# A change to a kernel

A Trainium2 kernel in Tile. Each change is traced through the code before it is run; then its result is given, and at the end why.

## The inputs

From the reference program:

~~~python
kernel_name = 'mk_gnn_ffn_d4_gnn_r16_f70b1a'
~~~

The reference program's inputs, by name, type and shape:

~~~text
x: float32 [3125, 256]
src: int32 [103125]
dst: int32 [103125]
edge_attr_64: float32 [103125, 64]
edge_type_8: int32 [103125]
edge_weight: float32 [103125]
node_type_4: int32 [3125]
L0_gnn_w: float32 [256, 256]
L0_gnn_b: float32 [256]
L0_ffn_sW1: float32 [256, 256]
L0_ffn_sb1: float32 [256]
L0_ffn_sW2: float32 [256, 128]
L0_ffn_sb2: float32 [128]
L0_ffn_sW3: float32 [128, 256]
L0_ffn_sb3: float32 [256]
L0_ffn_eW1: float32 [4, 256, 128]
L0_ffn_eb1: float32 [4, 128]
L0_ffn_eW2: float32 [4, 128, 64]
L0_ffn_eb2: float32 [4, 64]
L0_ffn_eW3: float32 [4, 64, 256]
L0_ffn_eb3: float32 [4, 256]
L0_ffn_gW: float32 [256, 4]
L0_ffn_gb: float32 [4]
L1_gnn_k_linears: float32 [4, 256, 256]
L1_gnn_q_linears: float32 [4, 256, 256]
L1_gnn_v_linears: float32 [4, 256, 256]
L1_gnn_a_linears: float32 [4, 256, 256]
L1_gnn_relation_att: float32 [8, 4, 64, 64]
L1_gnn_relation_msg: float32 [8, 4, 64, 64]
L1_gnn_relation_pri: float32 [8, 4]
L1_gnn_skip: float32 [4]
L1_ffn_gamma: float32 [256]
L1_ffn_beta: float32 [256]
L1_ffn_Wr: float32 [256, 8]
L1_ffn_br: float32 [8]
L1_ffn_W1: float32 [8, 256, 512]
L1_ffn_b1: float32 [8, 512]
L1_ffn_W2: float32 [8, 512, 256]
L1_ffn_b2: float32 [8, 256]
L2_gnn_Wq: float32 [256, 256]
L2_gnn_Wk: float32 [256, 256]
L2_gnn_Wv: float32 [256, 256]
L2_gnn_W1: float32 [64, 256]
L2_gnn_b1: float32 [256]
L2_gnn_W2: float32 [256, 8]
L2_gnn_b2: float32 [8]
L2_gnn_Wo: float32 [256, 256]
L2_gnn_bo: float32 [256]
L2_ffn_Wr: float32 [256, 8]
L2_ffn_br: float32 [8]
L2_ffn_ln_g: float32 [8, 256]
L2_ffn_ln_b: float32 [8, 256]
L2_ffn_W1: float32 [8, 256, 1024]
L2_ffn_b1: float32 [8, 1024]
L2_ffn_W2: float32 [8, 1024, 256]
L2_ffn_b2: float32 [8, 256]
L3_gnn_W: float32 [256, 256]
L3_gnn_a_src: float32 [256]
L3_gnn_a_dst: float32 [256]
L3_gnn_bias: float32 [256]
L3_ffn_Wr: float32 [256, 8]
L3_ffn_br: float32 [8]
L3_ffn_W1: float32 [8, 256, 256]
L3_ffn_b1: float32 [8, 256]
L3_ffn_g1: float32 [8, 256]
L3_ffn_be1: float32 [8, 256]
L3_ffn_m1: float32 [8, 256]
L3_ffn_v1: float32 [8, 256]
L3_ffn_W2: float32 [8, 256, 256]
L3_ffn_b2: float32 [8, 256]
L3_ffn_g2: float32 [8, 256]
L3_ffn_be2: float32 [8, 256]
L3_ffn_m2: float32 [8, 256]
L3_ffn_v2: float32 [8, 256]
L3_ffn_Wo: float32 [8, 256, 256]
L3_ffn_bo: float32 [8, 256]
~~~

## The kernel

This version passes the check below. Parts that the changes do not touch are left out, as marked.

~~~python
from contextlib import ExitStack
import concourse.bass as bass
import concourse.tile as tile
from concourse import mybir
from concourse.masks import make_identity
F = mybir.dt.float32
I32 = mybir.dt.int32
U32 = mybir.dt.uint32
AF = mybir.ActivationFunctionType
OP = mybir.AluOpType
AX = mybir.AxisListType
PSUM = bass.MemoryType.PSUM
DRAM = bass.MemoryType.DRAM
P = 128
N, NT = 3125, 25
NP = NT * P
E, ET = 103125, 808
EP = ET * P
C = 8
NCH = ET // C
D = 256
GROUPS = [list(range(t, min(t + 4, NT))) for t in range(0, NT, 4)]
SUM_TABLES = 4
SOFTMAX_TABLES = 8
BIG = 1e30
SKIPPED = 1 << 20
CAPS = [
    67, 44, 42, 40, 39, 38, 37, 36, 36, 35, 34, 34, 33, 33, 32, 31, 31, 30, 30, 29, 28, 27, 26, 25, 22,
]
OFFS = [sum(CAPS[:i]) for i in range(NT)]
# ... lines 31 to 36 stand in the diff
        self.tc, self.nc, self.a, self.out = tc, tc.nc, a, out
        nc = self.nc
        keep = self.keep = ctx.enter_context(tc.tile_pool(name="keep", bufs=1))
        self.x = keep.tile([P, NT, D], F, name="x")
        for g in GROUPS:
            t0, n = g[0], len(g)
            nc.sync.dma_start(
                self.x[:, t0 : t0 + n, :],
                a["x"][t0 * P : (t0 + n) * P].rearrange("(t p) d -> p t d", p=P),
            )
        self.ident = keep.tile([P, P], F, name="ident")
        make_identity(nc, self.ident)
        self.before = keep.tile([P, P], F, name="before")
        nc.gpsimd.memset(self.before, 1.0)
        nc.gpsimd.affine_select(
            out=self.before, in_=self.before, compare_op=OP.is_gt, fill=0.0, base=0,
            pattern=[[-1, P]], channel_multiplier=1,
        )
        self.order_i = keep.tile([P, NT], I32, name="order_i")
        self.start_i = keep.tile([P, NT], I32, name="start_i")
        self.count = keep.tile([P, NT], F, name="count")
        self.type_f = keep.tile([P, NT], F, name="type_f")
# ... lines 59 to 67 stand in the diff
        nc.vector.memset(self.ones, 1.0)
        self.eps5 = keep.tile([P, 1], F, name="eps5")
        nc.vector.memset(self.eps5, 1e-5)
        self.iota8 = keep.tile([P, 8], F, name="iota8")
        nc.gpsimd.iota(
            self.iota8, pattern=[[1, 8]], base=0, channel_multiplier=0,
            allow_small_or_imprecise_dtypes=True,
        )
    def load_edges(self, pool):
        nc, a = self.nc, self.a
        self.src_i = pool.tile([P, ET], I32, name="src_i")
# ... lines 79 to 85 left out
    def row_of_all(self, pool, vector, name):
        t = pool.tile([P, vector.shape[0]], F, name=name)
        self.nc.sync.dma_start(t, vector.partition_broadcast(P))
        return t
# ... lines 90 to 93 left out
    def matrix(self, pool, w, name, **kw):
        t = pool.tile([P, w.shape[0] // P, w.shape[1]], F, name=name, **kw)
        self.nc.sync.dma_start(t, w.rearrange("(c p) m -> p c m", p=P))
        return t
# ... lines 98 to 102 left out
    def layernorm(self, pool, src, name):
        nc = self.nc
        mv = pool.tile([P, NT, 2], F, name=name + "_mv")
        for t in range(NT):
            st = pool.tile([P, 6], F, name="ln_st", bufs=4)
            nc.vector.bn_stats(st, src[:, t, :])
            nc.vector.bn_aggr(mv[:, t, :], st)
        rs = pool.tile([P, NT], F, name=name + "_rs")
        nc.scalar.activation(rs, mv[:, :, 1], AF.Sqrt, bias=self.eps5)
        nc.vector.reciprocal(rs, rs)
        z = pool.tile([P, NT, D], F, name=name)
        for t in range(NT):
            nc.vector.tensor_scalar(
                z[:, t, :], src[:, t, :], mv[:, t, 0:1], rs[:, t : t + 1],
                op0=OP.subtract, op1=OP.mult,
            )
        return z
    def transposed(self, psum, rows, n):
        ps = psum.tile([P, 2, 512], F, name="tp")
# ... lines 122 to 127 left out
    def groups_transposed(self, pool, psum, z, name, scale=None, shift=None):
        nc, out = self.nc, []
        for g in GROUPS:
            n = len(g) * P
            ps = self.transposed(psum, lambda j: z[:, g[j], :], len(g))
            zt = pool.tile([P, 2, 512], F, name=f"{name}{g[0]}")
            if scale is None:
                nc.scalar.copy(zt[:, :, :n], ps[:, :, :n])
            else:
                for c in range(2):
                    nc.vector.tensor_scalar(
                        zt[:, c, :n], ps[:, c, :n], scale[:, c, :], shift[:, c, :],
                        op0=OP.mult, op1=OP.add,
                    )
            out.append(zt)
        return out
    def mm(self, ps, pairs):
        for i, (lhsT, rhs) in enumerate(pairs):
            self.nc.tensor.matmul(ps, lhsT, rhs, start=i == 0, stop=i == len(pairs) - 1)
# ... lines 147 to 150 left out
        ps = psum.tile([P, NT, 8], F, name="router", bufs=1)
        for g, zt in zip(GROUPS, zT):
# ... lines 153 to 165 left out
        nc.vector.tensor_reduce(m, s, axis=AX.X, op=OP.max)
# ... lines 167 to 170 left out
        nc.vector.tensor_reduce(m, s, axis=AX.X, op=OP.add)
        nc.vector.reciprocal(m, m)
        nc.vector.tensor_tensor(s, s, m.unsqueeze(2).to_broadcast([P, NT, n_out]), op=OP.mult)
# ... lines 174 to 176 left out
        at = pool.tile([P, NT, 8], U32, name="top_i")
# ... lines 178 to 202 left out
    def gather(self, pool, name, table, index):
        t = pool.tile([P, table.shape[1]], F, name=name)
        self.nc.gpsimd.indirect_dma_start(
            out=t, out_offset=None, in_=table,
            in_offset=bass.IndirectOffsetOnAxis(ap=index, axis=0),
        )
        return t
# ... lines 210 to 215 left out
    def repeated(self, pool, rows, col_f, ch):
        nc = self.nc
        cnt = pool.tile([P, C], F, name="rep_cnt")
        for c in range(C):
            scr = pool.tile([P, P], F, name="rep_scr")
            nc.vector.scalar_tensor_tensor(
                scr, rows[:, c * P : (c + 1) * P], col_f[:, ch * C + c : ch * C + c + 1],
                self.before, op0=OP.is_equal, op1=OP.mult, accum_out=cnt[:, c : c + 1],
# ... lines 224 to 226 left out
    def first_dst_chunk(self, pool, ch):
        cs = slice(ch * C, (ch + 1) * C)
        rows = self.edge_rows(pool, "dst", ch)
        rep = self.repeated(pool, rows, self.dst_f, ch)
# ... lines 231 to 237 stand in the diff
            pool = ctx.enter_context(tc.tile_pool(name="g0", bufs=1))
            dram = ctx.enter_context(tc.tile_pool(name="g0_dram", bufs=1, space=DRAM))
            table = dram.tile([NP, D], F, name="g0_table")
            sums = [dram.tile([NP + P, D], F, name=f"g0_sum{k}") for k in range(SUM_TABLES)]
            w_col = pool.tile([P, ET], F, name="w_col")
            nc.sync.dma_start(w_col, a["w_col"])
            b_all = self.row_of_all(pool, a["L0_gnn_b"], "g0_b")
            dinv = pool.tile([P, NT], F, name="dinv")
            spare = pool.tile([P, 1], F, name="spare")
            nc.gpsimd.iota(
                spare, pattern=[[0, 1]], base=NP, channel_multiplier=1,
                allow_small_or_imprecise_dtypes=True,
            )
            with ExitStack() as sub:
                sp = sub.enter_context(tc.tile_pool(name="g0_s", bufs=1))
                deg_in = sub.enter_context(tc.tile_pool(name="g0_d", bufs=3))
                psum = sub.enter_context(tc.tile_pool(name="g0_p", bufs=2, space=PSUM))
                zero = sp.tile([P, NT, D], F, name="g0_zero")
                nc.vector.memset(zero, 0.0)
# ... lines 257 to 307 stand in the diff
                for g, zt in zip(GROUPS, zT):
                    rows = deg_in.tile([P, 4, D], F, name="g0_rows")
                    for j, t in enumerate(g):
                        cols = slice(j * P, (j + 1) * P)
                        ps = psum.tile([P, D], F, name="g0_h")
                        self.mm(ps, [(zt[:, c, cols], w[:, c, :]) for c in range(2)])
                        nc.vector.tensor_scalar(
                            rows[:, j, :], ps, dinv[:, t : t + 1], None, op0=OP.mult
                        )
                    nc.sync.dma_start(
                        table[g[0] * P : (g[0] + len(g)) * P].rearrange("(t p) d -> p t d", p=P),
                        rows[:, : len(g), :],
                    )
# ... lines 321 to 327 stand in the diff
                    rep = self.repeated(wp, rows, self.src_f, ch)
                    gap = wp.tile([P, C], F, name="gap")
                    nc.vector.tensor_scalar(
                        gap, self.src_f[:, cs], spare, -1.0, op0=OP.subtract, op1=OP.mult
                    )
                    nc.vector.tensor_tensor(gap, gap, rep, op=OP.mult)
                    to = wp.tile([P, C], I32, name="to")
                    nc.vector.tensor_tensor(to, gap, self.src_f[:, cs], op=OP.add)
                    for c in range(C):
                        t = ch * C + c
                        msg = self.gather(wp, "msg", table, self.dst_i[:, t : t + 1])
                        same = wp.tile([P, P], F, name="same")
                        nc.vector.tensor_scalar(
                            same, rows[:, c * P : (c + 1) * P], self.src_f[:, t : t + 1],
                            w_col[:, t : t + 1], op0=OP.is_equal, op1=OP.mult,
                        )
                        ps = psum.tile([P, D], F, name="g0_u")
                        nc.tensor.matmul(ps, same, msg, start=True, stop=True)
                        u = wp.tile([P, D], F, name="u")
                        nc.scalar.copy(u, ps)
                        nc.gpsimd.indirect_dma_start(
                            out=sums[t % SUM_TABLES],
# ... lines 350 to 360 stand in the diff
                    n = len(g)
                    parts = []
                    for k, s in enumerate(sums):
                        part = wp.tile([P, 4, D], F, name=f"part{k}")
                        nc.sync.dma_start(
                            part[:, :n, :],
                            s[g[0] * P : (g[0] + n) * P].rearrange("(t p) d -> p t d", p=P),
                        )
                        parts.append(part[:, :n, :])
# ... lines 370 to 393 left out
    def edge_softmax(self, heads, q, q_idx, kv, kv_idx, tables, scale=None, more=None):
# ... lines 395 to 470 left out
        rows = pool.tile([P, 4, SOFTMAX_TABLES, width], F, name="joined")
# ... lines 472 to 477 left out
    def join_softmax(self, pool, tables, heads, g):
        nc, n, hd = self.nc, len(g), D // heads
        width, kt = heads * (hd + 1), SOFTMAX_TABLES
        rows = self.load_rows(pool, tables, g, width + heads)
# ... lines 482 to 491 left out
        for k in range(kt):
# ... lines 493 to 496 left out
            if k:
                nc.vector.tensor_tensor(
                    rows[:, :, 0, :width], rows[:, :, 0, :width], rows[:, :, k, :width], op=OP.add
                )
        v = rows[:, :, 0, :width].rearrange("p t (h d) -> p t h d", h=heads)
        den = most
        nc.vector.tensor_scalar(den, v[:, :, :, hd], 1e-20, None, op0=OP.max)
        nc.vector.reciprocal(den, den)
        agg = pool.tile([P, 4, D], F, name="j_agg")[:, :n, :]
        nc.vector.tensor_tensor(
            agg.rearrange("p t (h d) -> p t h d", h=heads), v[:, :, :, :hd],
# ... lines 508 to 514 stand in the diff
            wp = ctx.enter_context(tc.tile_pool(name="f0_w", bufs=3))
            psum = ctx.enter_context(tc.tile_pool(name="f0_p", bufs=2, space=PSUM))
            ps_t = ctx.enter_context(tc.tile_pool(name="f0_t", bufs=1, space=PSUM))
            n_exp = 4
            s1 = self.matrix(pool, a["L0_ffn_sW1"], "s1")
            s2 = self.matrix(pool, a["L0_ffn_sW2"], "s2")
            s3 = self.matrix(pool, a["L0_ffn_sW3"], "s3")
# ... lines 522 to 524 left out
            e1 = [self.matrix(pool, a["L0_ffn_eW1"][e], f"e1_{e}") for e in range(n_exp)]
# ... lines 526 to 533 left out
            zT = self.groups_transposed(pool, ps_t, z, "zT")
# ... lines 535 to 598 left out
    def gnn1_any(self):
        nc, tc, a = self.nc, self.tc, self.a
        heads, hd, n_rel = 4, 64, 8
        width = heads * (hd + 1)
        with ExitStack() as ctx:
# ... lines 604 to 631 left out
            with ExitStack() as sub:
# ... lines 633 to 635 left out
                ps_t = sub.enter_context(tc.tile_pool(name="g1_tp", bufs=1, space=PSUM))
# ... lines 637 to 679 left out
                    zt = wp.tile([P, 2, 512], F, name="zt")
# ... lines 681 to 763 left out
        wp = ctx.enter_context(tc.tile_pool(name=name + "_hw", bufs=2))
        psum = ctx.enter_context(tc.tile_pool(name=name + "_hp", bufs=2, space=PSUM))
# ... lines 766 to 789 left out
    def ffn1_dense(self):
        tc, a = self.tc, self.a
        with ExitStack() as ctx:
            pool = ctx.enter_context(tc.tile_pool(name="f1", bufs=1))
            ps_t = ctx.enter_context(tc.tile_pool(name="f1_t", bufs=1, space=PSUM))
# ... lines 795 to 798 left out
            with tc.tile_pool(name="f1_z", bufs=1) as zp:
# ... lines 800 to 809 left out
        heads, hd = 8, 32
# ... lines 811 to 906 left out
    def ffn2_dense(self):
        nc, tc, a = self.nc, self.tc, self.a
        with ExitStack() as ctx:
            pool = ctx.enter_context(tc.tile_pool(name="f2", bufs=1))
            ps_t = ctx.enter_context(tc.tile_pool(name="f2_t", bufs=1, space=PSUM))
# ... lines 912 to 915 left out
            with tc.tile_pool(name="f2_z", bufs=1) as zp:
# ... lines 917 to 942 left out
            hs = pool.tile([P, NT, D + 2], F, name="hs")
# ... lines 944 to 1049 left out
                        acc = wp.tile([P, D + 1], F, name="acc")
# ... lines 1051 to 1069 left out
    def ffn3_dense(self):
        nc, tc, a = self.nc, self.tc, self.a
        n_exp = 8
        with ExitStack() as ctx:
# ... lines 1074 to 1077 left out
            ps_t = ctx.enter_context(tc.tile_pool(name="f3_t", bufs=1, space=PSUM))
# ... lines 1079 to 1093 left out
            with tc.tile_pool(name="f3_z", bufs=1) as zp:
# ... lines 1095 to 1126 left out
    def plan(self, ctx):
        nc, tc, a = self.nc, self.tc, self.a
        dram = ctx.enter_context(tc.tile_pool(name="plan_dram", bufs=1, space=DRAM))
        pool = ctx.enter_context(tc.tile_pool(name="plan", bufs=1))
        psum = ctx.enter_context(tc.tile_pool(name="plan_p", bufs=1, space=PSUM))
# ... lines 1132 to 1138 stand in the diff
            after = pool.tile([P, ET], I32, name="after")
            nc.sync.dma_start(here, a["dst"].rearrange("(p e) -> p e", p=P))
            nc.vector.memset(after[:, ET - 1 :], SKIPPED)
            nc.sync.dma_start(
                after[: P - 1], a["dst"][1 : (P - 1) * ET + 1].rearrange("(p e) -> p e", e=ET)
            )
            nc.sync.dma_start(
                after[P - 1 :, : ET - 1], a["dst"][(P - 1) * ET + 1 :].unsqueeze(0)
# ... lines 1147 to 1152 left out
            last = pool.tile([P, ET], I32, name="last")
            nc.sync.dma_start(last, a["dst_col"][P - 1].partition_broadcast(P))
            node = pool.tile([P, NT], F, name="node")
            nc.gpsimd.iota(
                node, pattern=[[P, NT]], base=0, channel_multiplier=1,
                allow_small_or_imprecise_dtypes=True,
# ... lines 1159 to 1190 left out
                ps = psum.tile([P, P], F, name="turned")
# ... lines 1192 to 1200 left out
            end = psum.tile([P, P], F, name="turned")[:, :NT]
# ... lines 1202 to 1251 left out
            for t, k in enumerate(CAPS):
                nc.vector.memset(cap[:, t : t + 1], float(k))
            nc.vector.scalar_tensor_tensor(
                cap, self.count, 1.0, cap, op0=OP.mult, op1=OP.is_gt, accum_out=bad[:, 1:2]
            )
            nc.vector.tensor_tensor(bad[:, 0:1], bad[:, 0:1], bad[:, 1:2], op=OP.add)
            ps = psum.tile([P, P], F, name="turned")
            nc.tensor.matmul(ps[:1, :1], bad[:, 0:1], self.one_col, start=True, stop=True)
            nc.vector.tensor_scalar(self.flag, ps[:1, :1], 0.5, None, op0=OP.is_lt)
            yield
# ... lines 1262 to 1287 stand in the diff
                self.row_src, self.row_et, 3, None, op0=OP.logical_shift_right
            )
        return steps()
    def edge_scores(self, ctx, first, last):
        nc, tc, a, heads = self.nc, self.tc, self.a, 8
        pool = ctx.enter_context(tc.tile_pool(name="sc", bufs=1))
        wp = ctx.enter_context(tc.tile_pool(name="sc_w", bufs=2))
        ps_h = ctx.enter_context(tc.tile_pool(name="sc_h", bufs=1, space=PSUM))
        ps_s = ctx.enter_context(tc.tile_pool(name="sc_s", bufs=1, space=PSUM))
        w1 = pool.tile([64, D], F, name="w1")
        nc.sync.dma_start(w1, a["L2_gnn_W1"])
        b1 = self.columns(pool, a["L2_gnn_b1"], "b1")
        w2 = self.matrix(pool, a["L2_gnn_W2"], "w2")
        b2 = pool.tile([heads, 1], F, name="b2")
        nc.sync.dma_start(b2, a["L2_gnn_b2"].unsqueeze(1))
        def steps():
            for e0 in range(first, last, 512):
                ef = wp.tile([64, 512], F, name="ef")
                nc.sync.dma_start(ef, a["edge_t"][:, e0 : e0 + 512])
                h = wp.tile([P, 2, 512], F, name="eh")
                for f in range(2):
                    ps = ps_h.tile([P, 512], F, name="ph")
                    self.mm(ps, [(w1[:, f * P : (f + 1) * P], ef)])
                    nc.scalar.activation(h[:, f, :], ps, AF.Relu, bias=b1[:, f, :])
                ps = ps_s.tile([heads, 512], F, name="psc")
# ... lines 1313 to 1322 stand in the diff
        nc, tc = self.nc, self.tc
        with ExitStack() as ctx:
            dram = ctx.enter_context(tc.tile_pool(name="io_dram", bufs=1, space=DRAM))
            xd = dram.tile([NP, D], F, name="x_d")
            nc.sync.dma_start(xd.rearrange("(t p) d -> p t d", p=P), self.x)
            for t in range(NT):
                nc.gpsimd.indirect_dma_start(
                    out=self.x[:, t, :], out_offset=None, in_=xd,
                    in_offset=bass.IndirectOffsetOnAxis(ap=self.order_i[:, t : t + 1], axis=0),
                )
    def out_of_order(self):
        for t in range(NT):
            self.nc.gpsimd.indirect_dma_start(
                out=self.out,
                out_offset=bass.IndirectOffsetOnAxis(ap=self.order_i[:, t : t + 1], axis=0),
                in_=self.x[:, t, :], in_offset=None, bounds_check=N - 1, oob_is_err=False,
            )
    def to_table(self, table, rows, t):
        self.nc.gpsimd.indirect_dma_start(
            out=table,
            out_offset=bass.IndirectOffsetOnAxis(ap=self.order_i[:, t : t + 1], axis=0),
            in_=rows, in_offset=None,
        )
    def masks(self, pool):
        nc = self.nc
        col = pool.tile([P, CAPS[0]], F, name="col_no")
        nc.gpsimd.iota(
            col, pattern=[[1, CAPS[0]]], base=0, channel_multiplier=0,
            allow_small_or_imprecise_dtypes=True,
        )
        m = pool.tile([P, KS], F, name="mask")
        for t, k in enumerate(CAPS):
            nc.vector.tensor_scalar(
                m[:, OFFS[t] : OFFS[t] + k], col[:, :k], self.count[:, t : t + 1], -BIG,
                op0=OP.is_ge, op1=OP.mult,
# ... lines 1358 to 1360 left out
    def parts():
        for t, k in enumerate(CAPS):
            n = -(-k // KMAX)
            size = -(-k // n)
# ... lines 1365 to 1370 stand in the diff
        step_no = 0
        with ExitStack() as sub:
            kvp = sub.enter_context(tc.tile_pool(name="at_kv", bufs=13))
            wp = sub.enter_context(tc.tile_pool(name="at_w", bufs=2))
            psu = sub.enter_context(tc.tile_pool(name="at_u", bufs=2, space=PSUM))
            held = None
            for t, k0, k, first, final in self.parts():
# ... lines 1378 to 1382 left out
                for c0 in range(0, k, CH):
                    n = min(CH, k - c0)
                    kv = kvp.tile([P, CH, 2 * D], F, name="kv")
                    for c in range(n):
                        at = OFFS[t] + k0 + c0 + c
                        nc.gpsimd.indirect_dma_start(
                            out=kv[:, c, :], out_offset=None, in_=table,
                            in_offset=bass.IndirectOffsetOnAxis(ap=rows[:, at : at + 1], axis=0),
# ... lines 1391 to 1461 left out
        ps = psum.tile([P, 2, P], F, name="tt")
# ... lines 1463 to 1467 left out
    def gnn1_ordered(self):
        nc, tc, a = self.nc, self.tc, self.a
        heads, hd, n_rel = 4, 64, 8
        with ExitStack() as ctx:
# ... lines 1472 to 1486 left out
            with ExitStack() as sub:
# ... lines 1488 to 1490 left out
                ps_t = sub.enter_context(tc.tile_pool(name="o1_tp", bufs=1, space=PSUM))
# ... lines 1492 to 1545 left out
                    zt = wp.tile([P, 2, 512], F, name="zt")
# ... lines 1547 to 1596 left out
            with ExitStack() as sub:
# ... lines 1598 to 1606 left out
                def extra(t, k0, k):
                    at = OFFS[t] + k0
                    return mask[:, at : at + k].unsqueeze(1).to_broadcast([P, heads, k])
                def post(t, agg):
                    at = self.turned_tile(psum, wp, agg)
                    po = psum.tile([P, 4, D], F, name="o")
                    for ty in range(0, 4, 2):
                        self.mm(
                            po[:, ty : ty + 2, :],
                            [(at[:, c, :], wa[:, c, ty : ty + 2, :]) for c in range(2)],
# ... lines 1617 to 1635 stand in the diff
        with ExitStack() as ctx:
            pool = ctx.enter_context(tc.tile_pool(name="o2", bufs=1))
            dram = ctx.enter_context(tc.tile_pool(name="o2_dram", bufs=1, space=DRAM))
            kv_tab = dram.tile([NP, 2 * D], F, name="o2_kv")
            q_d = dram.tile([NP, D], F, name="o2_q")
            with ExitStack() as sub:
                sp = sub.enter_context(tc.tile_pool(name="o2_s", bufs=1))
                wp = sub.enter_context(tc.tile_pool(name="o2_w", bufs=2))
                psum = sub.enter_context(tc.tile_pool(name="o2_p", bufs=2, space=PSUM))
# ... lines 1645 to 1654 stand in the diff
                wkv = sp.tile([P, 2, 2, D], F, name="wkv")
                for i, name in enumerate(("Wk", "Wv")):
                    nc.sync.dma_start(
                        wkv[:, :, i, :], a["L2_gnn_" + name].rearrange("(c p) m -> p c m", p=P)
                    )
                z = self.layernorm(sp, self.x, "z")
                zT = self.groups_transposed(sp, psum, z, "zT")
                for g, zt in zip(GROUPS, zT):
                    n = len(g)
                    q_rows = wp.tile([P, 4, D], F, name="q_rows")
                    for j, t in enumerate(g):
                        cols = slice(j * P, (j + 1) * P)
# ... lines 1667 to 1678 left out
            with ExitStack() as sub:
                sp = sub.enter_context(tc.tile_pool(name="o2_fw", bufs=1))
                wp = sub.enter_context(tc.tile_pool(name="o2_f", bufs=2))
                psum = sub.enter_context(tc.tile_pool(name="o2_fp", bufs=2, space=PSUM))
                wo = self.matrix(sp, a["L2_gnn_Wo"], "wo")
# ... lines 1684 to 1690 stand in the diff
                    self.mm(
                        po, [(self.ones, bo)] + [(at[:, c, :], wo[:, c, :]) for c in range(2)]
                    )
                    nc.vector.tensor_tensor(self.x[:, t, :], self.x[:, t, :], po, op=OP.add)
                self.attend(heads, q_d, kv_tab, self.row_src, extra, post)
    def gnn3_ordered(self):
        nc, tc, a = self.nc, self.tc, self.a
        with ExitStack() as ctx:
            pool = ctx.enter_context(tc.tile_pool(name="o3", bufs=1))
            dram = ctx.enter_context(tc.tile_pool(name="o3_dram", bufs=1, space=DRAM))
# ... lines 1701 to 1706 left out
            mask = self.masks(pool)
# ... lines 1708 to 1723 left out
                        hs = wp.tile([P, D + 1], F, name="hs")
# ... lines 1725 to 1739 left out
            for t, k in enumerate(CAPS):
# ... lines 1741 to 1775 left out
                for c0, n, hv in chunks:
                    for c in range(n):
# ... lines 1778 to 1781 left out
                        nc.tensor.matmul(
                            u, self.ident, hv[:, c, :D], start=j == 0, stop=j == k
                        )
                acc = wp.tile([P, D], F, name="acc")
                nc.vector.scalar_tensor_tensor(
                    acc, u, most[:, 1:2], bias, op0=OP.mult, op1=OP.add
                )
# ... lines 1789 to 1800 stand in the diff
                self.scores_by_node()
                self.ffn1_dense()
                self.gnn2_ordered()
            self.ffn2_dense()
            self.gnn3_ordered()
# ... lines 1806 to 1811 stand in the diff
                with tc.tile_pool(name="first", bufs=2) as fp:
                    for ch in range(NCH):
                        self.first_dst_chunk(fp, ch)
                self.gnn1_any()
                self.ffn1_dense()
                self.gnn2_any()
                self.ffn2_dense()
# ... lines 1819 to 1827 stand in the diff
            self.out[: whole * P].rearrange("(t p) d -> p t d", p=P), self.x[:, :whole, :]
        )
        nc.sync.dma_start(self.out[whole * P :], self.x[: N - whole * P, whole, :])
def laid_out(inputs):
    import numpy as np
    a = {k: np.asarray(v) for k, v in inputs.items()}
    def edges(v, fill):
        return np.concatenate([v, np.full((EP - E,) + v.shape[1:], fill, v.dtype)])
    def cols(v):
        return v.reshape(-1, P).T
    src, dst = edges(a.pop("src"), NP - 1), edges(a.pop("dst"), NP - 1)
# ... lines 1839 to 1886 left out
~~~

## The check

Each version is built for the chip and then run in the instruction-level simulator with its race detector on. The run must end, and the outputs must be finite and agree with the reference within bounds. A version can fail by a data race, a semaphore race, a deadlock, NaN or inf, wrong values, a read of memory that it has not written, or a refusal by the build. The simulator fills memory that was never written with NaN and refuses most reads of bytes that still belong to an earlier tile. Tile gives a tile its slot at its first write; tiles of one tag take their slots in the order in which the code first writes them, while other ready work may be reordered; a deadlock over slots is found when the kernel is built.

## Change 1, to the kernel above

~~~diff
--- before.py
+++ after.py
@@ -31,6 +31,8 @@
 KS = sum(CAPS)
 KMAX = 44
 CH = 4
+GNN0_SCORES = 126
+BATCHES = [range(0, 5), range(5, 9), range(9, 13), range(13, 17), range(17, 21), range(21, 23), range(23, 25)]
 EPX = EP + P
 class Net:
     def __init__(self, ctx, tc, a, out):
@@ -59,9 +61,10 @@
         self.flag = keep.tile([1, 1], I32, name="flag")
         self.row_et = keep.tile([P, KS], I32, name="row_et")
         self.row_src = keep.tile([P, KS], I32, name="row_src")
+        self.weight = keep.tile([P, KS], F, name="weight")
         dram = ctx.enter_context(tc.tile_pool(name="keep_d", bufs=1, space=DRAM))
         self.type_d = dram.tile([NP], F, name="type_d")
-        self.score_d = [dram.tile([EP, 1], F, name=f"score_d{h}") for h in range(8)]
+        self.score_d = dram.tile([EP, 8], F, name="score_d")
         self.one_col = keep.tile([P, 1], F, name="one_col")
         nc.vector.memset(self.one_col, 1.0)
         self.ones = keep.tile([1, P], F, name="ones")
@@ -231,7 +234,59 @@
         self.nc.vector.scalar_tensor_tensor(
             self.first_dst[:, cs], rep, float(SKIPPED), self.dst_f[:, cs], op0=OP.mult, op1=OP.add
         )
-    def gnn0_edges(self, beside):
+    def degrees(self, sp, psum, dinv, wp, beside=lambda ch: None):
+        nc = self.nc
+        src_i = sp.tile([P, ET], I32, name="deg_src")
+        nc.sync.dma_start(src_i, self.a["src_col"])
+        w_col = sp.tile([P, ET], F, name="deg_w")
+        nc.sync.dma_start(w_col, self.a["w_col"])
+        part_i = sp.tile([P, 2, ET], I32, name="part_i")
+        nc.vector.tensor_scalar(
+            part_i[:, 0, :], src_i, 7, None, op0=OP.logical_shift_right
+        )
+        nc.vector.tensor_scalar(
+            part_i[:, 1, :], src_i, P - 1, None, op0=OP.bitwise_and
+        )
+        part = sp.tile([P, 2, ET], F, name="part")
+        nc.vector.tensor_copy(part, part_i)
+        iota = sp.tile([P, P], F, name="iota")
+        nc.gpsimd.iota(
+            iota, pattern=[[1, P]], base=0, channel_multiplier=0,
+            allow_small_or_imprecise_dtypes=True,
+        )
+        deg_ps = psum.tile([NT, P], F, name="deg", bufs=1)
+        for ch in range(NCH):
+            beside(ch)
+            cs = slice(ch * C, (ch + 1) * C)
+            hi = wp.tile([P, C, NT], F, name="hi")
+            lo = wp.tile([P, C, P], F, name="lo")
+            nc.vector.tensor_tensor(
+                lo, iota.unsqueeze(1).to_broadcast([P, C, P]),
+                part[:, 1, cs].unsqueeze(2).to_broadcast([P, C, P]), op=OP.is_equal,
+            )
+            nc.vector.tensor_tensor(
+                hi, iota[:, :NT].unsqueeze(1).to_broadcast([P, C, NT]),
+                part[:, 0, cs].unsqueeze(2).to_broadcast([P, C, NT]), op=OP.is_equal,
+            )
+            nc.vector.tensor_tensor(
+                hi, hi, w_col[:, cs].unsqueeze(2).to_broadcast([P, C, NT]), op=OP.mult
+            )
+            for c in range(C):
+                nc.tensor.matmul(
+                    deg_ps, hi[:, c, :], lo[:, c, :],
+                    start=ch == 0 and c == 0, stop=ch == NCH - 1 and c == C - 1,
+                )
+        deg_t = sp.tile([NT, P], F, name="deg_t")
+        nc.vector.tensor_copy(deg_t, deg_ps)
+        deg_p = psum.tile([P, NT], F, name="deg_p", bufs=1)
+        nc.tensor.transpose(deg_p, deg_t, self.ident[:NT, :NT])
+        pos = sp.tile([P, NT], F, name="deg_pos")
+        nc.vector.tensor_scalar(pos, deg_p, 0.0, None, op0=OP.is_gt)
+        nc.vector.tensor_scalar(dinv, deg_p, 1e-34, None, op0=OP.max)
+        nc.scalar.activation(dinv, dinv, AF.Sqrt)
+        nc.vector.reciprocal(dinv, dinv)
+        nc.vector.tensor_tensor(dinv, dinv, pos, op=OP.mult)
+    def gnn0_any(self):
         nc, tc, a = self.nc, self.tc, self.a
         with ExitStack() as ctx:
             self.load_edges(ctx.enter_context(tc.tile_pool(name="g0_edges", bufs=1)))
@@ -257,51 +312,7 @@
                 for s in sums:
                     nc.scalar.dma_start(s[:NP].rearrange("(t p) d -> p t d", p=P), zero)
                     nc.scalar.dma_start(s[NP:], zero[:, 0, :])
-                part_i = sp.tile([P, 2, ET], I32, name="part_i")
-                nc.vector.tensor_scalar(
-                    part_i[:, 0, :], self.src_i, 7, None, op0=OP.logical_shift_right
-                )
-                nc.vector.tensor_scalar(
-                    part_i[:, 1, :], self.src_i, P - 1, None, op0=OP.bitwise_and
-                )
-                part = sp.tile([P, 2, ET], F, name="part")
-                nc.vector.tensor_copy(part, part_i)
-                iota = sp.tile([P, P], F, name="iota")
-                nc.gpsimd.iota(
-                    iota, pattern=[[1, P]], base=0, channel_multiplier=0,
-                    allow_small_or_imprecise_dtypes=True,
-                )
-                deg_ps = psum.tile([NT, P], F, name="deg", bufs=1)
-                for ch in range(NCH):
-                    cs = slice(ch * C, (ch + 1) * C)
-                    hi = deg_in.tile([P, C, NT], F, name="hi")
-                    lo = deg_in.tile([P, C, P], F, name="lo")
-                    nc.vector.tensor_tensor(
-                        lo, iota.unsqueeze(1).to_broadcast([P, C, P]),
-                        part[:, 1, cs].unsqueeze(2).to_broadcast([P, C, P]), op=OP.is_equal,
-                    )
-                    nc.vector.tensor_tensor(
-                        hi, iota[:, :NT].unsqueeze(1).to_broadcast([P, C, NT]),
-                        part[:, 0, cs].unsqueeze(2).to_broadcast([P, C, NT]), op=OP.is_equal,
-                    )
-                    nc.vector.tensor_tensor(
-                        hi, hi, w_col[:, cs].unsqueeze(2).to_broadcast([P, C, NT]), op=OP.mult
-                    )
-                    for c in range(C):
-                        nc.tensor.matmul(
-                            deg_ps, hi[:, c, :], lo[:, c, :],
-                            start=ch == 0 and c == 0, stop=ch == NCH - 1 and c == C - 1,
-                        )
-                deg_t = sp.tile([NT, P], F, name="deg_t")
-                nc.vector.tensor_copy(deg_t, deg_ps)
-                deg_p = psum.tile([P, NT], F, name="deg_p", bufs=1)
-                nc.tensor.transpose(deg_p, deg_t, self.ident[:NT, :NT])
-                pos = sp.tile([P, NT], F, name="deg_pos")
-                nc.vector.tensor_scalar(pos, deg_p, 0.0, None, op0=OP.is_gt)
-                nc.vector.tensor_scalar(dinv, deg_p, 1e-34, None, op0=OP.max)
-                nc.scalar.activation(dinv, dinv, AF.Sqrt)
-                nc.vector.reciprocal(dinv, dinv)
-                nc.vector.tensor_tensor(dinv, dinv, pos, op=OP.mult)
+                self.degrees(sp, psum, dinv, deg_in)
                 z = self.layernorm(sp, self.x, "z")
                 zT = self.groups_transposed(sp, psum, z, "zT")
                 w = self.matrix(sp, a["L0_gnn_w"], "g0_w")
@@ -321,7 +332,6 @@
             with ExitStack() as sub:
                 wp = sub.enter_context(tc.tile_pool(name="g0_w", bufs=8))
                 psum = sub.enter_context(tc.tile_pool(name="g0_q", bufs=4, space=PSUM))
-                steps = beside(sub)
                 for ch in range(NCH):
                     cs = slice(ch * C, (ch + 1) * C)
                     rows = self.edge_rows(wp, "src", ch)
@@ -350,11 +360,6 @@
                             out_offset=bass.IndirectOffsetOnAxis(ap=to[:, c : c + 1], axis=0),
                             in_=u, in_offset=None, compute_op=OP.add,
                         )
-                    for s in steps:
-                        next(s, None)
-                for s in steps:
-                    for _ in s:
-                        pass
             with ExitStack() as sub:
                 wp = sub.enter_context(tc.tile_pool(name="g0_f", bufs=2))
                 for g in GROUPS:
@@ -508,7 +513,7 @@
             den.unsqueeze(3).to_broadcast([P, n, heads, hd]), op=OP.mult,
         )
         return agg
-    def ffn0(self):
+    def ffn0_dense(self):
         nc, tc, a = self.nc, self.tc, self.a
         with ExitStack() as ctx:
             pool = ctx.enter_context(tc.tile_pool(name="f0", bufs=1))
@@ -1132,7 +1137,7 @@
         start_d = dram.tile([(NT + 1) * P], F, name="start_d")
         key_d = dram.tile([NP], F, name="key_d")
         rec_d = dram.tile([NP, 4], F, name="rec_d")
-        idx_d = dram.tile([EP + P, 1], I32, name="idx_d")
+        edge_d = dram.tile([EP + P, 2], F, name="edge_d")
         wide = pool.tile([P, NP], F, name="wide")
         def steps():
             here = pool.tile([P, ET], I32, name="here")
@@ -1262,26 +1267,36 @@
             et_i = pool.tile([P, ET], I32, name="here")
             nc.sync.dma_start(et_i, a["et_col"])
             nc.vector.tensor_copy(wide[:, :ET], et_i)
+            w_col = pool.tile([P, ET], F, name="w_col")
+            nc.sync.dma_start(w_col, a["w_col"])
             src_rows = a["src"].rearrange("(t p) -> t p", p=P)
             for t0 in range(0, ET, P):
                 n = min(P, ET - t0)
                 sr = pool.tile([P, P], I32, name="src_at", bufs=2)
                 nc.sync.dma_start(sr[:n], src_rows[t0 : t0 + n])
+                both = pool.tile([P, P, 2], F, name="both", bufs=2)
                 ps = psum.tile([P, P], F, name="turned")
                 nc.tensor.transpose(ps[:n], wide[:, t0 : t0 + n], self.ident)
                 nc.vector.scalar_tensor_tensor(
-                    sr[:n], sr[:n], 8.0, ps[:n], op0=OP.mult, op1=OP.add
-                )
+                    both[:n, :, 0], sr[:n], 8.0, ps[:n], op0=OP.mult, op1=OP.add
+                )
+                ps = psum.tile([P, P], F, name="turned")
+                nc.tensor.transpose(ps[:n], w_col[:, t0 : t0 + n], self.ident)
+                nc.vector.tensor_copy(both[:n, :, 1], ps[:n])
                 nc.sync.dma_start(
-                    idx_d[t0 * P : (t0 + n) * P].rearrange("(t p) o -> t (p o)", p=P), sr[:n]
+                    edge_d[t0 * P : (t0 + n) * P].rearrange("(t p) o -> t (p o)", p=P),
+                    both[:n].rearrange("t p o -> t (p o)"),
                 )
                 yield
             for t, k in enumerate(CAPS):
                 cs = slice(OFFS[t], OFFS[t] + k)
+                got = pool.tile([P, CAPS[0], 2], F, name="got", bufs=3)
                 nc.gpsimd.indirect_dma_start(
-                    out=self.row_et[:, cs], out_offset=None, in_=idx_d,
+                    out=got[:, :k, :].rearrange("p k o -> p (k o)"), out_offset=None, in_=edge_d,
                     in_offset=bass.IndirectOffsetOnAxis(ap=self.start_i[:, t : t + 1], axis=0),
                 )
+                nc.vector.tensor_copy(self.row_et[:, cs], got[:, :k, 0])
+                nc.vector.tensor_copy(self.weight[:, cs], got[:, :k, 1])
                 if t % 3 == 2:
                     yield
             nc.vector.tensor_scalar(
@@ -1313,10 +1328,17 @@
                 self.mm(ps, [(w2[:, f, :], h[:, f, :]) for f in range(2)])
                 sc = wp.tile([heads, 512], F, name="sc")
                 nc.scalar.activation(sc, ps, AF.Identity, bias=b2)
-                for hh in range(heads):
-                    nc.sync.dma_start(
-                        self.score_d[hh][e0 : e0 + 512].rearrange("e o -> o e"), sc[hh : hh + 1]
-                    )
+                ps = ps_s.tile([P, 4, heads], F, name="pst")
+                for c in range(4):
+                    nc.tensor.transpose(
+                        ps[:, c, :], sc.rearrange("h (p c) -> h c p", c=4)[:, c, :],
+                        self.ident[:heads, :heads],
+                    )
+                by_edge = wp.tile([P, 4, heads], F, name="by_edge")
+                nc.vector.tensor_copy(by_edge, ps)
+                nc.sync.dma_start(
+                    self.score_d[e0 : e0 + 512].rearrange("(p c) h -> p c h", c=4), by_edge
+                )
                 yield
         return steps()
     def into_order(self):
@@ -1365,6 +1387,135 @@
             for i in range(n):
                 k0 = i * size
                 yield t, k0, min(size, k - k0), i == 0, i == n - 1
+    def gnn0_ordered(self):
+        nc, tc, a = self.nc, self.tc, self.a
+        with ExitStack() as ctx:
+            pool = ctx.enter_context(tc.tile_pool(name="o0", bufs=1))
+            dram = ctx.enter_context(tc.tile_pool(name="o0_dram", bufs=1, space=DRAM))
+            table = dram.tile([NP, D], F, name="o0_table")
+            dense = [dram.tile([P * NP, 1], F, name=f"dense{t}") for t in range(NT)]
+            place = pool.tile([P, KS], I32, name="place")
+            acc = pool.tile([P, NT, D], F, name="o0_acc")
+            b_all = self.row_of_all(pool, a["L0_gnn_b"], "g0_b")
+            dinv = pool.tile([P, NT], F, name="dinv")
+            col = pool.tile([P, CAPS[0]], F, name="col_no")
+            nc.gpsimd.iota(
+                col, pattern=[[1, CAPS[0]]], base=0, channel_multiplier=0,
+                allow_small_or_imprecise_dtypes=True,
+            )
+            row_at = pool.tile([P, 1], F, name="row_at")
+            nc.gpsimd.iota(
+                row_at, pattern=[[0, 1]], base=0, channel_multiplier=NP,
+                allow_small_or_imprecise_dtypes=True,
+            )
+            mp = ctx.enter_context(tc.tile_pool(name="o0_m", bufs=1))
+            def merge(batch):
+                for t in batch:
+                    k = CAPS[t]
+                    cs = slice(OFFS[t], OFFS[t] + k)
+                    w, count = self.weight[:, cs], self.count[:, t : t + 1]
+                    nc.vector.scalar_tensor_tensor(
+                        w, col[:, :k], count, w, op0=OP.is_lt, op1=OP.mult
+                    )
+                    far = mp.tile([P, CAPS[0]], F, name="far", bufs=2)[:, :k]
+                    nc.vector.tensor_scalar(
+                        far, col[:, :k], count, float(SKIPPED), op0=OP.is_ge, op1=OP.mult
+                    )
+                    nc.vector.scalar_tensor_tensor(
+                        place[:, cs], self.row_src[:, cs], row_at, far, op0=OP.add, op1=OP.add
+                    )
+                    src = mp.tile([P, CAPS[0]], F, name="src_k", bufs=2)[:, :k]
+                    nc.vector.tensor_copy(src, self.row_src[:, cs])
+                    eq = mp.tile([P, CAPS[0] ** 2], F, name="eq")[:, : k * k]
+                    eq = eq.rearrange("p (i j) -> p i j", j=k)
+                    nc.vector.tensor_tensor(
+                        eq, src.unsqueeze(2).to_broadcast([P, k, k]),
+                        src.unsqueeze(1).to_broadcast([P, k, k]), op=OP.is_equal,
+                    )
+                    nc.vector.tensor_tensor(
+                        eq, eq, w.unsqueeze(1).to_broadcast([P, k, k]), op=OP.mult
+                    )
+                    nc.vector.tensor_reduce(w, eq, axis=AX.X, op=OP.add)
+            def spread(batch):
+                for k in range(max(CAPS[t] for t in batch)):
+                    for t in batch:
+                        if k < CAPS[t]:
+                            at = OFFS[t] + k
+                            nc.gpsimd.indirect_dma_start(
+                                out=dense[t], out_offset=bass.IndirectOffsetOnAxis(
+                                    ap=place[:, at : at + 1], axis=0
+                                ),
+                                in_=self.weight[:, at : at + 1], in_offset=None,
+                                bounds_check=P * NP - 1, oob_is_err=False,
+                            )
+            scores = self.edge_scores(ctx, 0, GNN0_SCORES * 512)
+            with ExitStack() as sub:
+                sp = sub.enter_context(tc.tile_pool(name="o0_s", bufs=1))
+                wp = sub.enter_context(tc.tile_pool(name="o0_w", bufs=3))
+                zero = sp.tile([P, NP], F, name="zero")
+                nc.vector.memset(zero, 0.0)
+                for d in dense:
+                    nc.scalar.dma_start(d.rearrange("(p n) o -> p (n o)", p=P), zero)
+                merge(BATCHES[0])
+                spread(BATCHES[0])
+                h = sp.tile([P, NT, D], F, name="h")
+                with ExitStack() as inner:
+                    ip = inner.enter_context(tc.tile_pool(name="o0_i", bufs=1))
+                    psum = inner.enter_context(tc.tile_pool(name="o0_ip", bufs=1, space=PSUM))
+                    z = self.layernorm(ip, self.x, "z")
+                    zT = self.groups_transposed(ip, psum, z, "zT")
+                    w = self.matrix(ip, a["L0_gnn_w"], "g0_w")
+                    for g, zt in zip(GROUPS, zT):
+                        for j, t in enumerate(g):
+                            cols = slice(j * P, (j + 1) * P)
+                            ps = psum.tile([P, D], F, name="g0_h", bufs=2)
+                            self.mm(ps, [(zt[:, c, cols], w[:, c, :]) for c in range(2)])
+                            nc.scalar.copy(h[:, t, :], ps)
+                merge(BATCHES[1])
+                psum = sub.enter_context(tc.tile_pool(name="o0_p", bufs=1, space=PSUM))
+                self.degrees(
+                    sp, psum, dinv, wp, lambda ch: next(scores, None) if ch % 2 else None
+                )
+                for t in range(NT):
+                    nc.vector.tensor_scalar(
+                        h[:, t, :], h[:, t, :], dinv[:, t : t + 1], None, op0=OP.mult
+                    )
+                nc.sync.dma_start(table.rearrange("(t p) d -> p t d", p=P), h)
+            rp = ctx.enter_context(tc.tile_pool(name="o0_r", bufs=6))
+            hp = ctx.enter_context(tc.tile_pool(name="o0_h", bufs=10))
+            psum = ctx.enter_context(tc.tile_pool(name="o0_q", bufs=3, space=PSUM))
+            for i, batch in enumerate(BATCHES):
+                last = i == len(BATCHES) - 1
+                hs = [self.gather(hp, "h_own", table, self.order_i[:, t : t + 1]) for t in batch]
+                if not last:
+                    spread(BATCHES[i + 1])
+                if i + 2 < len(BATCHES):
+                    merge(BATCHES[i + 2])
+                rows = []
+                for t in batch:
+                    r = rp.tile([P, NP], F, name="dense_rows")
+                    nc.sync.dma_start(r, dense[t].rearrange("(p n) o -> p (n o)", p=P))
+                    rows.append(r)
+                for b in range(NT):
+                    if b % 2:
+                        next(scores, None)
+                    ps = psum.tile([P, D], F, name="g0_u")
+                    self.mm(ps, [(r[:, b * P : (b + 1) * P], v) for r, v in zip(rows, hs)])
+                    if i == 0:
+                        nc.scalar.copy(acc[:, b, :], ps)
+                    else:
+                        nc.vector.tensor_tensor(acc[:, b, :], acc[:, b, :], ps, op=OP.add)
+                    if last:
+                        nc.vector.scalar_tensor_tensor(
+                            acc[:, b, :], acc[:, b, :], dinv[:, b : b + 1], b_all,
+                            op0=OP.mult, op1=OP.add,
+                        )
+                        nc.vector.scalar_tensor_tensor(
+                            self.x[:, b, :], acc[:, b, :], 0.0, self.x[:, b, :],
+                            op0=OP.max, op1=OP.add,
+                        )
+            for _ in scores:
+                pass
     def attend(self, heads, q_d, table, rows, extra, post, steps=(), every=1):
         nc, tc = self.nc, self.tc
         hd = D // heads
@@ -1617,19 +1768,18 @@
                         )
                     for ty in range(4):
                         self.add_weighted(t, po[:, ty, :], gate[:, ty, t : t + 1])
-                mlp = self.edge_scores(sub, EP // 2, EP)
+                mlp = self.edge_scores(sub, GNN0_SCORES * 512, EP)
                 self.attend(heads, q_d, kv_tab, self.row_et, extra, post, [mlp], every=2)
                 for _ in mlp:
                     pass
     def scores_by_node(self):
         nc, heads = self.nc, 8
         for t, k in enumerate(CAPS):
-            for h in range(heads):
-                at = heads * OFFS[t] + h * k
-                nc.gpsimd.indirect_dma_start(
-                    out=self.scores[:, at : at + k], out_offset=None, in_=self.score_d[h],
-                    in_offset=bass.IndirectOffsetOnAxis(ap=self.start_i[:, t : t + 1], axis=0),
-                )
+            at = heads * OFFS[t]
+            nc.gpsimd.indirect_dma_start(
+                out=self.scores[:, at : at + heads * k], out_offset=None, in_=self.score_d,
+                in_offset=bass.IndirectOffsetOnAxis(ap=self.start_i[:, t : t + 1], axis=0),
+            )
     def gnn2_ordered(self):
         nc, tc, a = self.nc, self.tc, self.a
         heads, hd = 8, 32
@@ -1645,10 +1795,10 @@
                 mask = self.masks(sp)
                 for t, k in enumerate(CAPS):
                     v = self.scores[:, heads * OFFS[t] : heads * (OFFS[t] + k)]
-                    v = v.rearrange("p (h k) -> p h k", h=heads)
+                    v = v.rearrange("p (k h) -> p k h", h=heads)
                     nc.vector.tensor_tensor(
                         v, v,
-                        mask[:, OFFS[t] : OFFS[t] + k].unsqueeze(1).to_broadcast([P, heads, k]),
+                        mask[:, OFFS[t] : OFFS[t] + k].unsqueeze(2).to_broadcast([P, k, heads]),
                         op=OP.add,
                     )
                 wq = self.matrix(sp, a["L2_gnn_Wq"], "wq")
@@ -1684,7 +1834,7 @@
                 bo = self.row(sp, a["L2_gnn_bo"], "bo")
                 def extra(t, k0, k):
                     v = self.scores[:, heads * OFFS[t] : heads * (OFFS[t] + CAPS[t])]
-                    return v.rearrange("p (h k) -> p h k", h=heads)[:, :, k0 : k0 + k]
+                    return v.rearrange("p (k h) -> p h k", h=heads)[:, :, k0 : k0 + k]
                 def post(t, agg):
                     at = self.turned_tile(psum, wp, agg)
                     po = psum.tile([P, D], F, name="o")
@@ -1789,12 +1939,18 @@
                 nc.vector.scalar_tensor_tensor(acc, acc, 0.0, zt, op0=OP.max, op1=OP.add)
                 nc.vector.tensor_tensor(self.x[:, t, :], self.x[:, t, :], acc, op=OP.add)
     def gnn0(self):
-        self.gnn0_edges(lambda ctx: [self.plan(ctx), self.edge_scores(ctx, 0, EP // 2)])
+        pass
+    ffn0 = gnn1 = ffn1 = gnn2 = ffn2 = gnn3 = ffn3 = gnn0
     def store(self):
         nc, tc = self.nc, self.tc
+        with ExitStack() as ctx:
+            for _ in self.plan(ctx):
+                pass
         ordered = nc.values_load(self.flag, min_val=0, max_val=1)
         with tc.If(ordered > 0) as cmp:
+            self.gnn0_ordered()
             self.into_order()
+            self.ffn0_dense()
             self.gnn1_ordered()
             with tc.tile_pool(name="scores", bufs=1) as sp:
                 self.scores = sp.tile([P, 8 * KS], F, name="scores")
@@ -1806,6 +1962,8 @@
             self.ffn3_dense()
             self.out_of_order()
         with cmp.Else():
+            self.gnn0_any()
+            self.ffn0_dense()
             with tc.tile_pool(name="edges", bufs=1) as ep:
                 self.load_edges(ep)
                 self.first_dst = ep.tile([P, ET], I32, name="first_dst")
@@ -1819,9 +1977,6 @@
                 self.gnn3_any()
             self.ffn3_dense()
             self.store_any()
-    def gnn1(self):
-        pass
-    ffn1 = gnn2 = ffn2 = gnn3 = ffn3 = gnn1
     def store_any(self):
         nc, whole = self.nc, N // P
         nc.sync.dma_start(
~~~

### Trace

1. Hunks in order:
   - Constants `GNN0_SCORES`, `BATCHES`.
   - Keep pool gains `weight` [128,859]. `score_d` becomes one [EP,8] tensor.
   - `degrees` is lifted out of gnn0, with its own `deg_src`, `deg_w` and tag `deg`.
   - `gnn0_any` calls it and loses the `beside` steps.
   - `ffn0` is renamed.
   - Plan: `idx_d` becomes `edge_d` [EP+P,2], with new tags `both`, `got`, `w_col`.
   - `edge_scores`: transposes into tag `pst`, one store.
   - New `gnn0_ordered`.
   - mlp range, `scores_by_node` and the score layout.
   - `store` runs plan first, then branches.

2. Constants. The sum of CAPS is 859. The batches have 5,4,4,4,4,2,2 tiles, total 25, with no gap. EP = 808·128 = 103424, which is 202 blocks of 512. The first part takes 126 and `range(126*512, EP)` takes 76. In `degrees`, odd `ch` of 101 gives 50 steps. The batches offer 12 odd `b` each, 84 in all. 134 covers 126, and `for _ in scores` empties the generator in any case.

3. Plan record. Are both halves of `edge_d` written before the gather? `both[:n,:,0]` receives src·8+et, at most 25599, exact in fp32. `both[:n,:,1]` receives the transposed weight. For t0 = 0, n is 128; for the last t0 = 768, n is 40, so rows up to 808·128 are written. Each `turned` tile is evacuated before its slot is reused, because plan_p has one slot and Tile orders the reuse.

4. The P extra rows have no printed writer. Could their NaN reach `weight`, where `op0=is_lt, op1=mult` would give 0·NaN? A node's run begins no later than its first edge, and empty padding nodes sit at about E = 103125. A tail tile has cap 22, so it reads to about 103147, below 103424. The line that fills `start_i` is left out. With starts at or below E even 67 rows end at 103192, inside the written range.

5. Casts. `tensor_copy(self.row_et, got[:, :k, 0])` is a VectorE copy from SBUF float to int32 of whole numbers. `row_src` follows by a shift of 3. `got` has three slots, and each reader precedes reuse.

6. Score layout. `sc` column p·4+c is taken by `"h (p c) -> h c p"` at c, and the transpose writes [128,8] at `ps[:, c, :]`. Four transposes fill 32 fp32 in one bank; each overwrites its own columns, and nothing accumulates there. The store `"(p c) h -> p c h"` returns edge p·4+c to its own row. The gather brings k·8 contiguous values, k outer. The mask add and `extra` both read `(k h)`, so the orders agree. Do the score rows stay below EP? Again 103192 < 103424.

7. Merge, tile 0, k = 67. `w` becomes zero past `count`, then `eq[i,j]` is (src_i==src_j)·w_j, and the sum over j puts the total in every duplicate. `place` is src + p·3200 + far. The largest valid value is 409599. An invalid one is at least 1048576, over `bounds_check=P * NP - 1`, and is skipped. All are exact below 2^24.

8. Spread. Can one scatter hit an address twice, where the Trainium skill says only one write lands? Within one DMA each partition owns a distinct range of 3200, so indices are unique. Duplicate sources lie in different columns k and carry the same merged value; either order ends alike. The zero fill, the scatters and the row load all name tile `dense[t]`, so Tile orders them through its tracked accesses.

9. Order of the pipeline. Batch 0 is merged and spread first and batch 1 merged before the loop. Trip i spreads i+1 and merges i+2, so trip 0 spreads 1 and merges 2; trip 5 spreads 6 and merges nothing; trip 6 only reads. No tile is spread unmerged or read unspread.

10. Slots. `dense_rows` has 6 slots; trip 0 takes 5, trip 1 takes 4, and the old five are held until their 25 groups end. No reader in trip 0 needs a trip 1 tile, so no cycle appears. `h_own` has 10 slots against 5+4 live.

11. Arithmetic. lhsT = r[:, block b] is [own,src], rhs = own rows of dinv·h; the product sums per source node. `acc[:, b]` is copied at i = 0 and added afterwards. The last trip applies dinv, bias, relu and residual, all in node order, before `into_order`. A group of 2 to 5 matmuls has its own bank, so `start` clears no other group.

12. PSUM. Scores hold ph, psc, pst: 3 banks. Inner adds tp 2 and g0_h 2: 7. Later deg and deg_p give 5, and g0_u gives 6. In gnn1 the extra `pst` makes 3 beside at_u 2, tt 1, o 2: 8, if the hidden pool has one buffer and at_u one single-bank tag. The largest configuration that passed earlier allows that.

13. SBUF in bytes, at 32-byte padding: keep 38144, o0 30528, o0_m 19136, sc 1152, sc_w 16640, together 105600. `zero` and `h` add 38400 and inner 56800: 200800, against about 212992. After inner closes, degrees tiles 20544 and o0_w 14688 replace it: 179232. The row loop: 105600+76800+10240 = 192640. If each pool were held whole while inner is open, the sum would be 236032, over the limit. The degrees tiles are first written after inner in the code, and slots come at first write; whether the pool still reserves them earlier is not settled by any printed line.

14. Engines. ScalarE and VectorE evacuate PSUM; GpSimd only touches SBUF and DRAM. `plan` now closes before `values_load`, so `flag` is written before the branch. `degrees` loads `deg_src` itself, so nothing depends on `load_edges` in the ordered branch.

15. Weighing. Indices, orders and slots close. The riskiest new access is the scatter into `dense`, closed by `place` being unique per partition and by the `bounds_check` line. The main doubt is the 236032-byte reading of step 13, which would be a refusal by the build. By live tiles the peak is 200800 and fits, so a pass is the likelier forecast.

Verdict before the run: it passes the check (chance of passing: 62 in 100).

### Result

The version was refused by the build.

~~~text
ValueError: Not enough space for pool "o0_i" with 55.46875 kb per partition, max_allocated=0 in MemoryType.SB. There was 32.8125 kb per partition left
  Pool allocated at kernel.py:1463
  line 2029, in kernel: with tile.TileContext(nc) as tc, ExitStack() as ctx:
~~~

## Trying a fix

Step 13 found it: pools are held whole. Its 56800 bytes are the 55.46875 kb of `o0_i`; 32.8125 kb is 33600 bytes. The degrees tiles and `o0_w`, 35232 bytes, need not be reserved then. Opening their pools after `inner` supplies the missing 23200 bytes.

~~~diff
--- before.py
+++ after.py
@@ -1452,5 +1452,4 @@
             with ExitStack() as sub:
                 sp = sub.enter_context(tc.tile_pool(name="o0_s", bufs=1))
-                wp = sub.enter_context(tc.tile_pool(name="o0_w", bufs=3))
                 zero = sp.tile([P, NP], F, name="zero")
                 nc.vector.memset(zero, 0.0)
@@ -1473,7 +1472,9 @@
                             nc.scalar.copy(h[:, t, :], ps)
                 merge(BATCHES[1])
+                dp = sub.enter_context(tc.tile_pool(name="o0_d", bufs=1))
+                wp = sub.enter_context(tc.tile_pool(name="o0_w", bufs=3))
                 psum = sub.enter_context(tc.tile_pool(name="o0_p", bufs=1, space=PSUM))
                 self.degrees(
-                    sp, psum, dinv, wp, lambda ch: next(scores, None) if ch % 2 else None
+                    dp, psum, dinv, wp, lambda ch: next(scores, None) if ch % 2 else None
                 )
                 for t in range(NT):
~~~

With `o0_d` and `o0_w` opened later, 33600 + 35232 = 68832 bytes are free for the 56800 of `o0_i`. Once `inner` closes, both pools fit in its room, and the row loop totals about 192800 bytes. No tile, value or order of writes changes. The remaining risk is what the refusal hid: `gnn1_ordered`, partly left out, has `at_kv` at 106496 bytes beside the larger keep pool and one more PSUM tag, `pst`. Chance of passing: 66 in 100.

The patched version passed the check.

The pass confirms that opening `o0_d` and `o0_w` after `inner` closes cures the refusal; the patched version was not run on a chip. The batch work stays as the change wrote it. Tiles of `degrees` that take over the room of `o0_i` wait for its last uses. By the code, `acc`, 25600 bytes first written in the batch loop, could be opened later instead. The forecast's doubt about `gnn1_ordered`, partly left out, did not come true in this check.

## Why change 1 failed

The deciding rule follows from the message's two figures and the sums of the open pools: a pool is charged whole while it is open, including tiles whose first write comes later in the code. The limit that the figures imply, 212832 bytes, is close to the 208 KiB that the Trainium skill's SBUF page calls about usable. Before the change the work of `degrees` was inline in `gnn0_edges`, with its tiles in `sp` and `deg_in`, and no `gnn0_ordered` held such tiles beside an inner pool.

On a chip. The build refuses this version, so no program exists and nothing reaches a chip.

The trace in hindsight. Step 13 held the answer as its second reading, then called the point unsettled, citing that "slots come at first write", and step 15 chose "By live tiles the peak is 200800".

The forecast rested on the view that the first-write rule for a tile's slot also governs the area of its pool. The printed structure points the other way. `with ExitStack() as inner:` opens "o0_i" inside `sub` and closes it before `self.degrees`. That scoping saves space only if closing a pool is what returns its bytes. `sp` and `wp` were entered before `inner` and stayed open through `degrees`, so their later tiles belonged in the sum at the opening of "o0_i".

The limit used in step 13, 212992, is 160 bytes above what the message implies, which does not alter the finding.

To carry over. When a change nests new SBUF pools, add up every tag of every pool still open at each pool opening, including tags first written after the inner pool closes.
